# A change to a kernel

A Trainium2 kernel in raw Bass. Each change is traced through the code before it is run; then its result is given, and at the end why.

## The inputs

From the reference program:

~~~python
kernel_name = 'mk_hybrid_d1_jaxref_r8_4f3e2b'
~~~

The reference program's inputs, by name, type and shape:

~~~text
L0_attn_a_x: float32 [2, 1024, 128]
L0_attn_a_Wq1: float32 [128, 128]
L0_attn_a_Wq2: float32 [128, 128]
L0_attn_a_Wk1: float32 [128, 128]
L0_attn_a_Wk2: float32 [128, 128]
L0_attn_a_Wv: float32 [128, 256]
L0_attn_a_Wc: float32 [256, 128]
L0_attn_a_lq1: float32 [16, 8]
L0_attn_a_lk1: float32 [16, 8]
L0_attn_a_lq2: float32 [16, 8]
L0_attn_a_lk2: float32 [16, 8]
L0_attn_b_Wq: float32 [128, 1024]
L0_attn_b_Wk: float32 [128, 1024]
L0_attn_b_Wv: float32 [128, 1024]
L0_attn_b_Wo: float32 [1024, 128]
L0_attn_b_Wa: float32 [128, 16]
L0_attn_b_ba: float32 [16]
L0_ffn_router_w: float32 [8, 128]
L0_ffn_w_gate: float32 [8, 128, 512]
L0_ffn_w_up: float32 [8, 128, 512]
L0_ffn_w_down: float32 [8, 512, 128]
~~~

## The kernel

This version passes the check below. Parts that the changes do not touch are left out, as marked.

~~~python
import math
from contextlib import ExitStack
import concourse.bass as bass
from concourse import mybir
F32 = mybir.dt.float32
BF16 = mybir.dt.bfloat16
U32 = mybir.dt.uint32
ALU = mybir.AluOpType
ACT = mybir.ActivationFunctionType
AX = mybir.AxisListType
P = 128
LAMBDA_INIT = 0.8 - 0.6 * math.exp(-0.3 * (2 - 1))
# ... lines 13 to 18 left out
class Chain:
    def __init__(self, eng, sem, base=0):
        self.eng, self.sem, self.n, self.base = eng, sem, 0, base
    def link(self, ins):
        self.n += 1
        ins.then_inc(self.sem, 1)
        self.eng.wait_ge(self.sem, self.base + self.n)
# ... lines 26 to 52 left out
def diff_attention(nc, X, W3, ident, identb, io, router_w, scratch, norm, route, const, load_next):
    NB, NTOK, D, H, HS = 2, 1024, 128, 16, 8
    NT = NB * NTOK // P
# ... lines 56 to 66 left out
    with ExitStack() as ctx:
        def sb(name, shape, dt=F32):
            return ctx.enter_context(nc.sbuf_tensor(name, shape, dt))
        def sem(name):
            return nc.alloc_semaphore(name)
        NQ = 3
        half = NQ * 2 * NTOK // 2
# ... lines 74 to 78 left out
        QS, KS = (W3[:, i * half:(i + 1) * half].bitcast(BF16).rearrange("p (s h n) -> p s h n", s=NQ, h=2)
                  for i in range(2))
        g_loaded = [nc.alloc_semaphore(f"g_loaded{i}") for i in range(NQ)]
# ... lines 82 to 97 left out
        XNT, W, WVC = behind[:, 0:NTOK * NB], behind[:, 2048:2560].rearrange("p (i n) -> p i n", i=4), behind[:, 2560:2816]
# ... lines 99 to 110 left out
        with ExitStack() as c2:
# ... lines 112 to 116 left out
            XN, stats, mv = sb2("XN", [P, NT, D]), sb2("stats", [P, NT, 6]), sb2("mv", [P, NT, 2])
            ve, rstd = (sb2(n, [P, NT]) for n in ("ve", "rstd"))
# ... lines 119 to 130 left out
            wv_centred, v_done, v_taken = map(s2, ("wv_centred", "v_done", "v_taken"))
            (rows_set, mask_zero, row_step, factors_set, wr_zero, wr_ready, ln_var, ln_sd, xn_ready, xt_done, xt_copied,
             chain_s, row_done, first_ready, rest_ready, second_ready, row_ready, lsum_ready) = map(
# ... lines 134 to 138 left out
            (rw_loaded, wc_loaded, centre_set, rwc_done, rwc_copied, wct_done, wct_copied, wcr_done, wcr_copied,
             lx_done) = map(s2, ("rw_loaded", "wc_in", "centre_set", "rwc_done", "rwc_copied", "wct_done", "wct_copied",
                                  "wcr_done", "wcr_copied", "lx_done"))
            rows = [(qk, h, c) for c in range(2) for h in range(2) for qk in range(2)]
            with nc.Block() as block:
# ... lines 144 to 179 left out
                def _(pe):
                    def turn_x(q):
                        if q >= 2:
                            pe.wait_ge(xt_copied, q - 1)
                        for t in range(4 * q, 4 * q + 4):
                            pe.wait_ge(xn_ready, t + 1)
                            last = nc.tensor.transpose(tp[:, q % 2, (t % 4) * P:(t % 4 + 1) * P], XN[:, t, :], ident[:])
# ... lines 187 to 226 left out
                def _(act):
# ... lines 228 to 248 left out
                    nc.scalar.activation(WCX[:, :, P:], pv[:, 0, 0:2 * E].rearrange("p (k e) -> p k e", e=E), ACT.Copy,
                                         scale=1.0 - LAMBDA_INIT).then_inc(wcr_copied, 1)
                    deviation(1)
                    act.wait_ge(factors_set, 1)
                    for n in range(len(rows) + 1):
                        if n < len(rows):
# ... lines 255 to 257 left out
                            nc.scalar.activation(first[:, n % 3], pp[:, n % 3, :], ACT.Identity, bias=above[:, 5:6])\
                              .then_inc(first_ready, 1)
                        if n:
# ... lines 261 to 263 left out
                            nc.scalar.activation(second[:, (n - 1) % 3], rest[:, (n - 1) % 3], ACT.Copy,
                                                 scale=factor[:, rows[n - 1][0], 1:2]).then_inc(second_ready, 1)
# ... lines 266 to 272 left out
                def _(dve):
                    chain = Chain(dve, chain_s)
                    def variance(b):
# ... lines 276 to 280 left out
                        for t in range(BT * b, BT * b + BT):
                            last = nc.vector.bn_aggr(mv[:, t, :], stats[:, t, :])
                        chain.link(last)
                        nc.vector.tensor_scalar_add(ve[:, BT * b:BT * b + BT], mv[:, BT * b:BT * b + BT, 1], LN_EPS)\
                          .then_inc(ln_var, 1)
                    def reciprocal(b):
                        dve.wait_ge(ln_sd, b + 1)
                        chain.link(nc.vector.reciprocal(rstd[:, BT * b:BT * b + BT], sdev[:, BT * b:BT * b + BT]))
                    def normalise(q):
                        for t in range(4 * q, 4 * q + 4):
                            nc.vector.tensor_scalar(XN[:, t, :], X[:, t, :], mv[:, t, 0:1], rstd[:, t:t + 1],
# ... lines 292 to 343 left out
        with ExitStack() as c2:
# ... lines 345 to 368 left out
            (wc_scaled, eps_set, pool_sq, c_step, tp_done, tp_free, y_ready, sq_ready, var_ready, sd_ready, rs_ready,
             yn_ready, yn_last, yt_done, ynt_ready, oc_done, x_added) = map(
# ... lines 371 to 379 left out
            (unit_done, values_taken, p0_ready, dve_rest, xf_ready, pool_rest, p1_ready, p2_ready, vpad, ones_set, lexp_ready,
             lam_step) = map(s2, ("a_unit_done", "a_values_taken", "a_p0_ready", "a_dve_rest", "a_xf_ready", "a_pool_rest",
                                  "a_p1_ready", "a_p2_ready", "a_vpad", "a_ones_set", "a_lexp_ready", "a_lam_step"))
            tri_step = s2("tri_step")
            const_s, s1_done, s1_free, m_rows, m_part, mdve = map(
                s2, ("b_const", "s1_done", "s1_free", "m_rows", "m_part", "mdve"))
            s2_done, exp_done, mask_done, pv_done, pv_free = map(
# ... lines 387 to 435 left out
            with nc.Block() as block:
                @block.sync
                def _(sp):
                    sp.wait_ge(const_s, 1)
                    def m_store(g):
                        sp.wait_ge(s1_free, slot_of["turn", g, 0] + 1)
                        for a, base in enumerate(HALF):
                            for t in range(2):
                                sp.dma_start(QS[base + KR + t:base + KR + t + 1, g % NQ]
# ... lines 445 to 455 left out
                    for g in range(1, G):
# ... lines 457 to 460 left out
                        if g + 2 < G:
# ... lines 462 to 464 left out
                            load_operands(sp, g + 2, (g + 2) % NQ)
# ... lines 466 to 468 left out
                def _(pe):
                    def max_slot(n):
                        kind, g, i = slots[n]
                        s, b = g % NQ, n % 2
# ... lines 473 to 478 left out
                        if i == 0:
                            if g:
                                pe.wait_ge(g_loaded[s], len(range(g, 0, -NQ)) * NLOAD)
# ... lines 482 to 508 left out
                    def score_pair(g, i, h):
                        s, pieces = g % NQ, t2[i]
# ... lines 511 to 519 left out
                    def value_step(g, n, part):
# ... lines 521 to 527 left out
                        for i, kb, shift, col, end in spans:
                            mid = min(max(col + cut - done, col), end)
                            done += end - col
                            if mid > col:
                                parts[0].append((i, kb, shift, col, mid))
                            if end > mid:
                                parts[1].append((i, kb, shift, mid, end))
# ... lines 535 to 545 left out
                        for m, (i, kb, shift, col, end) in enumerate(parts[part]):
                            last = m == len(parts[part]) - 1 and (part == 1 or not parts[1])
                            for u in range(U):
                                slot = ((g * N2 + i) * U + u) % NPB
                                ins = nc.tensor.matmul(PV[32 * u:32 * u + 32, shift + col:shift + end],
# ... lines 551 to 652 left out
                def _(act):
# ... lines 654 to 681 left out
                    for n in range(G * N2):
                        g, i = divmod(n, N2)
                        for u in range(U):
# ... lines 685 to 696 left out
                            nc.scalar.activation(PB[:, j % NPB, :], S2[:, j % 3, :], ACT.Exp, scale=SC).then_inc(exp_done, 1)
                    def deviation(lo, hi):
                        act.wait_ge(var_ready, hi)
                        nc.scalar.activation(sd[:, lo:hi], var[:, lo:hi], ACT.Sqrt, scale=1.0 / 16, bias=eps[:])\
# ... lines 701 to 728 left out
                def _(pool):
                    nc.gpsimd.memset(KS[:, 1:NQ].rearrange("p s h n -> p (s h n)").bitcast(U32), TWO_BF16_ONES)\
# ... lines 731 to 939 left out
    NT = 16
# ... lines 941 to 950 left out
    E, NT, SLOTS = Router.E, Router.NT, Router.SLOTS
# ... lines 952 to 958 left out
    NT, SLOTS = Router.NT, Router.SLOTS
# ... lines 960 to 972 left out
    E, NT, SLOTS = Router.E, Router.NT, Router.SLOTS
# ... lines 974 to 1093 left out
    iv, NT = lists["iv"], Router.NT
# ... lines 1095 to 1123 left out
def moe(nc, tag, X, W3, ident, scratch, norm, route, const, statistics_done, deviations_done, experts_loaded, loads, store=None, follow=None,
        ready=None, later_choice=False):
    E, FF, NT, SLOTS = Router.E, Router.FF, Router.NT, Router.SLOTS
# ... lines 1127 to 1129 left out
    NQ, TQ = 4, 4
# ... lines 1131 to 1139 left out
    with ExitStack() as ctx:
        def sb(name, shape, dt=F32):
            return ctx.enter_context(nc.sbuf_tensor(f"{tag}_{name}", shape, dt))
# ... lines 1143 to 1146 left out
        stats, mv, sd, rstd, shift = norm["stats"], norm["mv"], norm["sd"], sb("rstd", [P, NT]), sb("shift", [P, HT])
# ... lines 1148 to 1166 left out
        GB = sb("GB", [P, 2, 2, TQ, P]) if follow is None else follow["GB"]
# ... lines 1168 to 1172 left out
        (step_done, var_ready, sd_ready, scale_ready, shift_ready, xn_ready, xn_late, rca_done, rcb_done, far_ready,
         far_turned) = sems(
            "step_done var_ready sd_ready scale_ready shift_ready xn_ready xn_late rca_done rcb_done far_ready far_turned")
# ... lines 1176 to 1189 left out
        weighted, first_added, second_added, summed, sums_step = sems("weighted first_added second_added summed sums_step")
# ... lines 1191 to 1194 left out
        def quarter(q):
            return slice(TQ * q, TQ * q + TQ)
        def result_rows(k, q):
            return YD[k * NTOK:(k + 1) * NTOK, :].rearrange("(p t) d -> p t d", t=NT)[:, quarter(q), :]
# ... lines 1199 to 1201 left out
        def results_in(eng, k):
            all_stored(eng, SLOTS)
            for q in range(2):
                eng.dma_start(GB[:, q, k], result_rows(k, 2 + q)).then_inc(gathered[q][k], 16)
        def gathers_upto(s):
            return EARLY if s < LISTED else min(s + 9, SLOTS)
        with nc.Block() as block:
            @block.sync
            def _(sp):
                def rows_out(q, ready, count):
                    sp.wait_ge(ready, count)
                    sp.dma_start(XD[q * TQ * P:(q + 1) * TQ * P, :].rearrange("(t p) d -> p t d", p=P),
                                 (XNL if q >= 2 else XNE)[:, quarter(q % 2), :]).then_inc(xn_stored[q // 2], 16)
# ... lines 1215 to 1230 left out
                if store is not None:
                    for q in range(2):
                        sp.wait_ge(summed, q + 1)
# ... lines 1234 to 1267 left out
            def _(pe):
# ... lines 1269 to 1335 left out
                def next_rows_turn(q):
                    for j in range(TQ):
                        pe.wait_ge(next_rows, TQ * q + j + 1)
                        last = nc.tensor.transpose(GP[:, q, j * P:(j + 1) * P], follow["XN"][:, TQ * q + j, :], ident[:])
# ... lines 1340 to 1349 left out
            def _(act):
                def deviations(lo, hi):
                    nc.scalar.activation(sd[:, lo:hi], mv[:, lo:hi, 1], ACT.Sqrt, bias=norm["eps"][:]).then_inc(sd_ready, 1)
                def early_rows():
                    act.wait_ge(shift_ready, 1)
                    for t in range(HT):
                        nc.scalar.activation(XNE[:, t, :], X[:, t, :], ACT.Identity, scale=rstd[:, t:t + 1],
                                             bias=shift[:, t:t + 1]).then_inc(xn_ready, 1)
# ... lines 1358 to 1388 left out
                for s in range(SLOTS):
# ... lines 1390 to 1394 left out
                    if s == WEIGHTS:
                        act.wait_ge(far_ready, 1)
                        nc.scalar.activation(far_turn[:], far[:], ACT.Tanh, scale=0.5).then_inc(far_turned, 1)
                def weigh(q):
                    act.wait_ge(gathered[q][1], 16)
                    for t in range(TQ):
                        tile = TQ * (2 + q) + t
                        nc.scalar.activation(GB[:, q, 1, t], GB[:, q, 1, t], ACT.Copy,
                                             scale=wts[:, 1, tile:tile + 1]).then_inc(weighted, 1)
# ... lines 1404 to 1407 left out
                else:
                    act.wait_ge(next_moments, 2)
                    nc.scalar.activation(sd[:, 0:HT], mv[:, 0:HT, 1], ACT.Sqrt, bias=norm["eps"][:]).then_inc(next_deviations, 1)
                    act.wait_ge(next_shifted, 1)
                    for t in range(HT):
                        nc.scalar.activation(follow["XN"][:, t], X[:, t], ACT.Identity, scale=rstd[:, t:t + 1],
                                             bias=shift[:, t:t + 1]).then_inc(next_rows, 1)
# ... lines 1415 to 1418 left out
            def _(dve):
                chain = Chain(dve, step_done)
                def scale(n, lo, hi, early):
                    dve.wait_ge(sd_ready, n)
                    last = nc.vector.reciprocal(rstd[:, lo:hi], sd[:, lo:hi])
                    last.then_inc(scale_ready, 1)
                    dve.wait_ge(scale_ready, n)
                    if early:
                        nc.vector.scalar_tensor_tensor(out=shift[:], in0=mv[:, 0:HT, 0], scalar=-1.0, in1=rstd[:, 0:HT], op0=ALU.mult,
                                                       op1=ALU.mult).then_inc(shift_ready, 1)
                def distances():
                    chain.link(nc.vector.tensor_tensor(far[:], top[:, :, 1], top[:, :, 0], ALU.subtract))
                    nc.vector.tensor_tensor(far[:], far[:], rstd[:], ALU.mult).then_inc(far_ready, 1)
# ... lines 1432 to 1436 left out
                def moments(lo, hi):
                    for t in range(lo, hi):
                        last = nc.vector.bn_aggr(mv[:, t], stats[:, t])
                    last.then_inc(var_ready, 1)
                def late_rows(lo, hi):
                    for t in range(lo, hi):
                        nc.vector.tensor_scalar(XNL[:, t - HT], X[:, t], mv[:, t, 0:1], rstd[:, t:t + 1], ALU.subtract, ALU.mult)\
# ... lines 1444 to 1446 left out
                if ready is None:
                    scale(1, 0, statistics_done, True)
# ... lines 1449 to 1476 left out
                if statistics_done < NT:
                    scale(2, statistics_done, NT, False)
                elif ready is not None:
                    scale(1, 0, NT, False)
# ... lines 1481 to 1503 left out
                def early_sums(t):
# ... lines 1505 to 1507 left out
                    for k, added in ((0, first_added), (1, second_added)):
# ... lines 1509 to 1511 left out
                        if k == 0:
                            dve.wait_ge(first_added, t + 2)
                def early_moments(t):
# ... lines 1515 to 1518 left out
                    for u in range(t, t + 4):
                        last = nc.vector.bn_aggr(mv[:, u], stats[:, u])
                    last.then_inc(next_moments, 1)
                def next_scales():
                    dve.wait_ge(next_deviations, 1)
                    nc.vector.reciprocal(rstd[:, 0:HT], sd[:, 0:HT]).then_inc(next_scaled, 1)
                    dve.wait_ge(next_scaled, 1)
                    dve.wait_ge(next_moments, 2)
                    nc.vector.scalar_tensor_tensor(out=shift[:], in0=mv[:, 0:HT, 0], scalar=-1.0, in1=rstd[:, 0:HT], op0=ALU.mult,
# ... lines 1528 to 1564 left out
                for q in range(2 if follow is None else 0):
                    dve.wait_ge(gathered[q][0], 16)
                    for t in range(TQ):
                        tile = TQ * (2 + q) + t
                        last = nc.vector.scalar_tensor_tensor(out=X[:, tile, :], in0=GB[:, q, 0, t],
# ... lines 1570 to 1572 left out
                    dve.wait_ge(weighted, TQ * q + TQ)
                    dve.wait_ge(sums_step, q + 1)
                    nc.vector.tensor_tensor(X[:, quarter(2 + q), :], X[:, quarter(2 + q), :], GB[:, q, 1], ALU.add)\
                      .then_inc(summed, 1)
def decay_attention(nc, X, ident, weights, LR, norm, route, front, ready):
    NQ, TQ = 4, 4
    XNT, GB, gathered, wts, WAX, ba, XN = (front[k] for k in ("XNT", "GB", "gathered", "wts", "WAX", "ba", "XN"))
    NT, CPS, D, H, DH = 16, 8, 128, 16, 64
# ... lines 1581 to 1583 left out
    with ExitStack() as ctx:
        def sb(name, shape, dt=F32):
            return ctx.enter_context(nc.sbuf_tensor("d_" + name, shape, dt))
        def sem(name):
            return nc.alloc_semaphore("d_" + name)
        WQ, WK, WV, WOX, w_loaded = weights
        E = Router.E
        LX, lg = route["LX"], route["lg"]
        triu = sb("triu", [P, P])
        gate_d = sb("gate", [P, 4])
        LTS = sb("LTS", [P, 2, P])
        LQ = sb("LQ", [P, 2, H, P])
        ones = sb("ones", [P, P])
        la, L, nL, eL, wk = (sb(n, [P, NT, H]) for n in ("la", "L", "nL", "eL", "wk"))
        dec = sb("dec", [P, NT, HP])
        S = sb("S", [P, HP, 2, VW])
        V1 = sb("V1", [P, 2, H, VW])
        xc = sb("xc", [P, 2, P])
        etmp = sb("etmp", [P, 4, 512])
        enegs = sb("enegs", [P, 2, 512])
        Kn = sb("Kn", [P, 2, H * DH])
        QT = sb("QT", [P, 2, HP, P])
        KT = sb("KT", [P, 2, HP, P])
        KS = sb("KS", [P, 2, H * DH])
        SD = sb("SD", [P, HP, 2, VW])
        DM = sb("DM", [P, 4, 2, 2, P])
        WB = sb("WB", [P, 2, 2, 2, P])
        ox = sb("ox", [P, 4, VW])
# ... lines 1612 to 1618 stand in the diff
            return slice(TQ * q, TQ * q + TQ)
        def opens(t):
            return t % CPS == 0
        def carried(t, k=0):
            return 4 * (t - (t + CPS - 1) // CPS) + (0 if opens(t) else k)
        rd = sb("rd", [P, H])
        YN = sb("YN", [P, H * DH])
        YTS = sb("YTS", [P, HP, P])
        def psum(name, shape):
            return ctx.enter_context(nc.psum_tensor("d_" + name, shape, F32))
        PA, AT = psum("PA", [P, 2, 512]), psum("AT", [P, 2, 512])
        OI, OX = psum("OI", [P, 512]), psum("OX", [P, 512])
        TR, SU = psum("TR", [P, 4, P]), psum("SU", [P, 512])
        names = ("xc_ready", "proj_done", "elu_done", "v_done", "exp_done", "yt_done", "yt_copied", "kt_done",
                 "kt_copied", "at_done", "expd_done", "neg_done", "w_done", "inter_done", "intra_done",
                 "ox_ready", "comb_done", "rd_step", "rd_ready", "yn_done", "wo_done", "x_added", "su_done", "ks_done",
                 "sd_done", "supd_done", "masked", "stats_done", "moments_done")
        (xc_ready, proj_done, elu_done, v_done, exp_done, yt_done, yt_copied, kt_done,
         kt_copied, at_done, expd_done, neg_done, w_done, inter_done, intra_done,
         ox_ready, comb_done, rd_step, rd_ready, yn_done, wo_done, x_added, su_done, ks_done,
         sd_done, supd_done, masked, stats_done, moments_done) = map(sem, names)
        ROWS_TURNED = (AT[:, 0], AT[:, 1], AT[:, 0], AT[:, 1])
        ZP, LP, LTOT, LTP = OX, SU[:, 0:NT * H], TR[:].rearrange("p j n -> p (j n)")[:, 0:NT * H], AT[:, 0]
        LAST_TURNED = (TR[:].rearrange("p j n -> p (j n)"), PA[:, 1])
        LAST_OUT, LAST_YTS = PA[:, 0], KT[:, NT % 2]
        last_yn, last_turned, last_copied, last_out = map(sem, ("last_yn", "last_turned", "last_copied", "last_out"))
        LR0 = (AT[:, 1], OI[:])
        laB = KS[:, 1].rearrange("p (h n) -> p h n", n=P)
        first_values = (SU[:], TR[:].rearrange("p j n -> p (j n)"))
        lq_loaded = [sem(f"lq_loaded{b}") for b in range(2)]
        lab_ready, rows_done, best_d = map(sem, ("lab_ready", "rows_done", "best"))
        (const_d, ez_ready, lz_ready, la_ready, l_done, rem_ready, l_ready, e_ready,
         lt_done, lt_copied, lt_stored, nl_ready, cut_ready) = map(
            sem, ("const", "ez_ready", "lz_ready", "la_ready", "l_done",
                  "rem_ready", "l_ready", "e_ready", "lt_done", "lt_copied", "lt_stored", "nl_ready", "cut_ready"))
        (weighted, first_added, summed, front_step, moments_ready, dev_ready, scale_ready, rows_ready, rows_turned,
# ... lines 1655 to 1661 stand in the diff
        FIRST_MARKED = 2 * CPS + 3 * 2
        list_step, counted, guessed, root_step, moved, early_rows, rows_stored, lists_read = map(
            sem, ("list_step", "counted", "guessed", "root_step", "moved", "early_rows", "rows_stored", "lists_read"))
        def constants():
            nc.gpsimd.memset(ones[:], 1.0).then_inc(const_d, 1)
            nc.gpsimd.memset(triu[:], 1.0).then_inc(const_d, 1)
            nc.gpsimd.wait_ge(const_d, 2)
            nc.gpsimd.affine_select(out=triu[:], in_=triu[:], compare_op=ALU.is_ge, fill=0.0, base=0,
                                    pattern=[[1, P]], channel_multiplier=-1).then_inc(const_d, 1)
            nc.gpsimd.memset(V1[:, :, :, DH:VW], 1.0).then_inc(const_d, 1)
            nc.gpsimd.memset(S[:], 0.0).then_inc(const_d, 1)
        with nc.Block() as block:
            @block.sync
            def _(sp):
                sp.wait_ge(lt_copied, 1)
                sp.dma_start(LR.rearrange("(g t) h n -> (t h) g n", g=2), LTS[:]).then_inc(lt_stored, 16)
                sp.wait_ge(lt_stored, 16)
                for t in range(NT):
                    if t >= 2:
                        sp.wait_ge(expd_done, (t - 1) * 4)
                    lo = HG if t == 0 else 0
                    sp.dma_start(LQ[:, t % 2, lo:].rearrange("p h n -> p (h n)"),
                                 LR[t, lo:].rearrange("h n -> (h n)").partition_broadcast(P)).then_inc(lq_loaded[t % 2], 16)
# ... lines 1685 to 1692 left out
            def _(pe):
# ... lines 1694 to 1700 left out
                            pe.wait_ge(elu_done, n * 4 + (c - 1))
                        project_natural(b, c, WK, c)
                def values(n, b, c):
                    pe.wait_ge(elu_done, n * 4 + (c + 1))
                    project_natural(b, c, WV, c)
                def queries(n, b, c):
                    pe.wait_ge(v_done, n * 2 + (c + 1))
                    for j in range(4):
                        hp = 4 * c + j
                        last = nc.tensor.matmul(PA[:, c, j * P:(j + 1) * P], WQ[:, hp * P:(hp + 1) * P], xc[:, b],
                                                start=True, stop=True)
                    last.then_inc(proj_done, 1)
                def keys_turn(n, b, c):
                    if c:
                        pe.wait_ge(kt_copied, n * 2 + 1)
                    else:
                        pe.wait_ge(elu_done, n * 4 + 2)
                        if from_(n, 2):
                            pe.wait_ge(yt_copied, (n - 1) * 2)
                        elif n == 1:
                            pe.wait_ge(v_done, 2)
                    for j in range(4):
                        hp = 4 * c + j
                        last = nc.tensor.transpose(TR[:, j], Kn[:, b, hp * P:(hp + 1) * P], ident[:])
# ... lines 1725 to 1731 stand in the diff
                    if q == NQ - 2:
                        pe.wait_ge(turned_copied, 1)
                    elif q == NQ - 1:
                        pe.wait_ge(last_turned_copied, 1)
                    for t in range(TQ * q, TQ * q + TQ):
                        last = nc.tensor.matmul(ZP[:, t * HE:(t + 1) * HE], XNT[:, t * P:(t + 1) * P], WAX[:],
                                                start=True, stop=True)
                    if q == NQ - 1:
                        last.then_inc(z_done, 1)
                def rows_of_first(g):
                    for h in range(4):
                        last = nc.tensor.matmul(LR0[g][:, h * P:(h + 1) * P], laB[:, 4 * g + h], triu[:], start=True, stop=True)
                    last.then_inc(rows_done, 1)
                def decays_summed():
                    laf = la[:].rearrange("p t h -> p (t h)")
                    nc.tensor.matmul(LP, triu[:], laf, start=True, stop=True).then_inc(l_done, 1)
                    rows_of_first(0)
                    nc.tensor.matmul(LTOT, ones[:], laf, start=True, stop=True).then_inc(l_done, 1)
                def rows_of_decays():
                    pe.wait_ge(l_ready, 1)
                    for g in range(2):
                        last = nc.tensor.transpose(LTP[:, g * P:(g + 1) * P],
                                                   L[:, CPS * g:CPS * g + CPS].rearrange("p t h -> p (t h)"), ident[:])
                    last.then_inc(lt_done, 1)
# ... lines 1756 to 1929 left out
                pe.wait_ge(last_turned_copied, 1)
# ... lines 1931 to 1951 left out
            def _(act):
                def exp_(n, k, j, done=None):
# ... lines 1954 to 1958 left out
                    nc.scalar.activation(enegs[:, k % 2], PA[:, j % 2], ACT.Relu, scale=-1.0).then_inc(neg_done, 1)
                    act.wait_ge(neg_done, n * 4 + (k + 1))
                    nc.scalar.activation(etmp[:, k], enegs[:, k % 2], ACT.Exp, scale=-1.0).then_inc(exp_done, 1)
# ... lines 1962 to 1978 left out
                def exp_decay(t, b, i):
# ... lines 1980 to 1983 left out
                    for j in range(4):
                        h = 4 * i + j
                        last = nc.scalar.activation(DM[:, i, j % 2, j // 2], LQ[:, b, h], ACT.Exp, bias=nL[:, t, h:h + 1])
                    last.then_inc(expd_done, 1)
                def weigh_results(q):
                    act.wait_ge(gathered[q - 2][1], 16)
                    for t in range(TQ):
                        nc.scalar.activation(GB[:, q - 2, 1, t], GB[:, q - 2, 1, t], ACT.Copy,
                                             scale=wts[:, 1, TQ * q + t:TQ * q + t + 1]).then_inc(weighted, 1)
                def deviations(ts):
                    act.wait_ge(moments_ready, 2)
                    nc.scalar.activation(sd[:, ts], mv[:, ts, 1], ACT.Sqrt, bias=norm["eps"][:]).then_inc(dev_ready, 1)
# ... lines 1996 to 1999 left out
                def first_neg(k):
                    act.wait_ge(proj_done, k + 1)
                    nc.scalar.activation(enegs[:, k], PA[:, k], ACT.Relu, scale=-1.0).then_inc(neg_done, 1)
                def first_exp(k):
                    act.wait_ge(neg_done, k + 1)
                    nc.scalar.activation(etmp[:, k], enegs[:, k % 2], ACT.Exp, scale=-1.0 if k < 2 else 1.0).then_inc(exp_done, 1)
# ... lines 2006 to 2008 left out
                def decays():
# ... lines 2010 to 2013 left out
                    nc.scalar.activation(lz[:], ez[:], ACT.Ln, bias=ones[:, 0:1]).then_inc(lz_ready, 1)
                def first_exp_decay(g):
                    act.wait_ge(rows_done, g + 1)
                    act.wait_ge(nl_ready, 1)
                    for j in range(4):
                        h = 4 * g + j
                        last = nc.scalar.activation(DM[:, g, j % 2, j // 2], LR0[g][:, j * P:(j + 1) * P], ACT.Exp,
                                                    bias=nL[:, 0, h:h + 1])
# ... lines 2022 to 2030 left out
                def rows_of_sequence(lo, hi):
                    act.wait_ge(moved, 1)
                    for t in range(lo, hi):
                        nc.scalar.activation(ready["rows"][:, t], X[:, t], ACT.Identity, scale=tmp["root"][:, t:t + 1],
                                             bias=tmp["shift"][:, t:t + 1]).then_inc(early_rows, 1)
                def step(t, b, last=False):
                    first = isinstance(t, int) and t == 0
                    n, nb = t + 1, 1 - b
                    if not first:
                        exp_decay(t, b, 1)
                    if t in (CPS + 5, CPS + 6):
                        rows_of_sequence(4 * (t - CPS - 5), 4 * (t - CPS - 4))
                    if not last:
                        exp_(n, 0, 0)
                        exp_(n, 1, 1)
                    exp_decay(t, b, 2)
                    for c in range(2):
                        if not last:
                            v_copy(n, nb, c)
                        if not first:
                            yt_copy(t - 1, c)
                    exp_decay(t, b, 3)
                    if not last:
                        for c in range(2):
                            kt_copy(n, nb, c)
                            exp_(n, 2 + c, 4 + c)
                        exp_decay(n, nb, 0)
                weigh_results(2)
                weigh_results(3)
# ... lines 2060 to 2065 stand in the diff
                turned_copy(2)
                first_kt_copy(0)
                first_kt_copy(1)
                first_exp(2)
                first_exp(3)
                decays()
                nc.scalar.activation(gone[:, 1:2], ident[:, 0:1], ACT.Exp)
                first_exp_decay(0)
                factors()
                first_exp_decay(1)
                step(0, 0)
                step(1, 1)
                over_pairs(act, 2, NT - 1, step)
                step(NT - 1, (NT - 1) % 2, last=True)
                for c in range(2):
                    act.wait_ge(last_turned, c + 1)
                    nc.scalar.activation(LAST_YTS[:, 4 * c:4 * c + 4].rearrange("p k n -> p (k n)"), LAST_TURNED[c], ACT.Copy)\
                      .then_inc(last_copied, 1)
                act.wait_ge(moments_done, NT - 2)
                nc.scalar.activation(norm["sd"][:, 0:NT - 2], norm["mv"][:, 0:NT - 2, 1], ACT.Sqrt, bias=norm["eps"][:])
            @block.gpsimd
            def _(pool):
                def x_copy(n, b):
                    if from_(n, 2):
                        pool.wait_ge(proj_done, (n - 1) * 6)
                    if n // TQ == NQ - 2:
                        pool.wait_ge(turned_copied, 1)
# ... lines 2093 to 2098 stand in the diff
                    nc.gpsimd.affine_select(out=DM[:, i].rearrange("p a r n -> p (a r) n"),
                                            in_=DM[:, i].rearrange("p a r n -> p (a r) n"),
                                            compare_op=ALU.is_ge, fill=0.0, base=0,
                                            pattern=[[0, 4], [1, P]], channel_multiplier=-1).then_inc(masked, 1)
                def keys_decayed(t, b):
                    pool.wait_ge(elu_done, t * 4 + 2)
                    if from_(t, 2):
                        pool.wait_ge(su_done, (t - 1) * 2)
                    nc.gpsimd.tensor_tensor(KS[:, b].rearrange("p (h v) -> p h v", v=DH),
                                            Kn[:, b].rearrange("p (h v) -> p h v", v=DH),
                                            wk[:, bass.ds(t, 1), :].rearrange("p o h -> p (o h)").unsqueeze(2)
                                            .to_broadcast([P, H, DH]), ALU.mult).then_inc(ks_done, 1)
                def state_decayed(t, c):
                    if from_(t, 1):
                        pool.wait_ge(supd_done, t * 2 + (c - 1))
                    q = slice(4 * c, 4 * c + 4)
                    nc.gpsimd.tensor_tensor(SD[:, q].rearrange("p k h v -> p k (h v)"),
                                            S[:, q].rearrange("p k h v -> p k (h v)"),
                                            dec[:, bass.ds(t, 1), q].rearrange("p o h -> p (o h)").unsqueeze(2)
                                            .to_broadcast([P, 4, 2 * VW]), ALU.mult).then_inc(sd_done, 1)
                def divide(t, b):
                    pool.wait_ge(rd_ready, t + 1)
                    if from_(t, 1):
                        pool.wait_ge(yt_done, t * 2)
# ... lines 2123 to 2145 left out
                    first = isinstance(t, int) and t == 0
                    mask(t, 1)
                    if not first:
                        divide(t - 1, 1 - b)
                    if not last:
                        state_decayed(t, 1)
                    if t == CPS + 2:
                        roots(0, 1)
                    mask(t, 2)
                    if last:
                        gathers(0, ready["early"] // 2)
                    if t < NT - 2:
                        keys_decayed(t + 1, 1 - b)
                    if t == CPS + 2:
                        roots(1, 3)
                    mask(t, 3)
                    if t < NT - 2:
                        state_decayed(t + 1, 0)
                    if copy:
                        x_copy(t + 2, b)
                    if not last:
                        mask(t + 1, 0)
                    else:
                        gathers(ready["early"] // 2, ready["early"])
# ... lines 2170 to 2175 stand in the diff
                pool.wait_ge(e_ready, 4)
                keys_decayed(0, 0)
                step(0, 0)
                step(1, 1)
                over_pairs(pool, 2, NT - 2, step)
                step(NT - 2, (NT - 2) % 2, copy=False)
                step(NT - 1, (NT - 1) % 2, last=True, copy=False)
            @block.vector
            def _(dve):
                def elu(n, k, j, dst):
                    dve.wait_ge(exp_done, n * 4 + (k + 1))
                    nc.vector.scalar_tensor_tensor(out=dst, in0=PA[:, j % 2], scalar=0.0, in1=etmp[:, k], op0=ALU.max,
                                                   op1=ALU.add).then_inc(elu_done, 1)
                def elu_keys(n, b):
                    if from_(n, 2):
                        dve.wait_ge(kt_done, (n - 1) * 2)
                        dve.wait_ge(ks_done, n - 1)
                    for c in range(2):
                        elu(n, c, c, Kn[:, b, c * 512:(c + 1) * 512])
                def elu_queries(n, b):
                    if from_(n, 2):
                        if carried(n - 1):
                            dve.wait_ge(inter_done, carried(n - 1))
# ... lines 2199 to 2273 left out
                def guess():
                    ts = slice(0, CPS)
                    dve.wait_ge(moments_done, CPS)
                    places.link(nc.vector.tensor_scalar(tmp["half"], mv[:, ts, 1], LN_EPS, None, ALU.add))
# ... lines 2278 to 2287 left out
                def lists_inside(t):
# ... lines 2289 to 2297 left out
                    elif t == CPS + 4:
                        dve.wait_ge(root_step, 12)
                        nc.vector.scalar_tensor_tensor(out=tmp["shift"], in0=mv[:, 0:CPS, 0], scalar=-1.0, in1=tmp["root"],
                                                       op0=ALU.mult, op1=ALU.mult).then_inc(moved, 1)
                        marks(1)
                        lanes(1)
                    elif t == CPS + 5:
                        marks(0)
                        lanes(0)
                    elif t == CPS + 6:
                        make_sources(nc, places, lists, tmp["token"], 0, ready["early"], ready["sourced"])
                        first_experts(nc, places, lists, tmp["sover"], tmp["sef"], ready["early"], ready["etab_ready"])
                    elif t == CPS + 7:
                        make_targets(nc, places, lists, tmp["row"], tmp["empty"], 0, ready["early"], ready["targeted"])
                        nc.vector.tensor_copy(tmp["turn"], tmp["half"]).then_inc(lists_read, 1)
                fronts = Chain(dve, front_step)
                def add_first(q):
                    dve.wait_ge(gathered[q - 2][0], 16)
                    for t in range(TQ * q, TQ * q + TQ):
                        last = nc.vector.scalar_tensor_tensor(out=X[:, t, :], in0=GB[:, q - 2, 0, t % TQ],
                                                              scalar=wts[:, 0, t:t + 1], in1=X[:, t, :], op0=ALU.mult,
                                                              op1=ALU.add)
                    last.then_inc(first_added, 1)
                def add_second(q):
                    dve.wait_ge(weighted, TQ * (q - 1))
                    dve.wait_ge(first_added, q - 1)
                    nc.vector.tensor_tensor(X[:, quarter(q), :], X[:, quarter(q), :], GB[:, q - 2, 1], ALU.add)\
                      .then_inc(summed, 1)
                def row_moments(q):
                    dve.wait_ge(summed, q - 1)
                    for t in range(TQ * q, TQ * q + TQ):
                        last = nc.vector.bn_stats(stats[:, t], X[:, t])
                    fronts.link(last)
                    for t in range(TQ * q, TQ * q + TQ):
                        last = nc.vector.bn_aggr(mv[:, t], stats[:, t])
                    last.then_inc(moments_ready, 1)
                def late_rows():
                    late = slice(2 * TQ, NT)
                    dve.wait_ge(dev_ready, 1)
# ... lines 2337 to 2343 stand in the diff
                    dve.wait_ge(proj_done, (1, 2, 4, 5)[k])
                    dve.wait_ge(exp_done, k - 1)
                    nc.vector.tensor_scalar(enegs[:, k % 2], PA[:, k % 2], 0.0, None, ALU.min).then_inc(neg_done, 1)
                def last_turned_copy():
                    dve.wait_ge(rows_turned, 2)
                    nc.vector.tensor_copy(XNT[:, (NQ - 1) * TQ * P:], ROWS_TURNED[NQ - 1]).then_inc(last_turned_copied, 1)
                def decay_terms():
                    zr = ZP[:, 0:NT * HE].rearrange("p (t h) -> p t h", h=HE)
                    dve.wait_ge(z_done, 1)
                    nc.vector.tensor_tensor(zz[:], zr[:, :, 0:H], ba[:].unsqueeze(1).to_broadcast([P, NT, H]), ALU.add)\
                      .then_inc(z_step, 1)
                    dve.wait_ge(z_step, 1)
                    nc.vector.scalar_tensor_tensor(out=mz[:], in0=zz[:], scalar=-1.0, in1=zz[:], op0=ALU.mult, op1=ALU.min)\
                      .then_inc(mz_ready, 1)
                    nc.vector.tensor_tensor(LX[:], zr[:, :, H:], sd[:].unsqueeze(2).to_broadcast([P, NT, E]), ALU.mult)\
                      .then_inc(z_taken, 1)
                def decays():
                    dve.wait_ge(lz_ready, 1)
                    nc.vector.scalar_tensor_tensor(out=la[:], in0=zz[:], scalar=0.0, in1=lz[:], op0=ALU.min,
                                                   op1=ALU.subtract).then_inc(la_ready, 1)
                def first_logs(g):
                    nc.vector.tensor_copy(laB[:, 4 * g:4 * g + 4], la[:, 0, 4 * g:4 * g + 4].unsqueeze(2).to_broadcast([P, 4, P]))\
                      .then_inc(lab_ready, 1)
                def sums_of_decays():
# ... lines 2368 to 2388 left out
                def moments(t):
                    dve.wait_ge(stats_done, t + 1)
                    nc.vector.bn_aggr(norm["mv"][:, t], norm["stats"][:, t]).then_inc(moments_done, 1)
# ... lines 2392 to 2408 left out
                        choose(t - 2)
                    lists_inside(t)
                    combine(t, b, 2)
                    weigh(t, 3)
                    if not last:
                        elu_queries(n, nb)
                    if t >= 2 and (t - 2) % 4 == 3:
                        mark_experts(nc, choices, route, t - 5, 4)
                    if last:
                        last_outputs(t, b, 0)
                    combine(t, b, 3)
                    if last:
                        last_outputs(t, b, 1)
                    else:
                        reciprocals(t, b)
                        weigh(n, 0)
                    if not first:
                        add_out(t - 1)
                def first_values_copy(c):
                    dve.wait_ge(proj_done, 3 if c == 0 else 6)
                    nc.vector.tensor_copy(V1[:, 0, 8 * c:8 * c + 8, 0:DH],
                                          first_values[c].rearrange("p (h v) -> p h v", v=DH)).then_inc(v_done, 1)
                dve.wait_ge(front["first_loaded"], 16 * 3)
                fronts.link(nc.vector.tensor_scalar_add(ba[:], ba[:], front["shift"]))
# ... lines 2433 to 2439 stand in the diff
                elu(0, 0, 0, Kn[:, 0, 0:512])
                last_turned_copy()
                elu(0, 1, 1, Kn[:, 0, 512:1024])
                dve.wait_ge(const_d, 4)
                first_values_copy(0)
                first_neg(2)
                decay_terms()
                first_neg(3)
                elu(0, 2, 4, QT[:, 0, 0:4].rearrange("p k q -> p (k q)"))
                elu(0, 3, 5, QT[:, 0, 4:8].rearrange("p k q -> p (k q)"))
                first_values_copy(1)
                decays()
                dve.wait_ge(la_ready, 1)
                first_logs(0)
                first_logs(1)
                sums_of_decays()
                rows_copy()
                cut()
                weigh(0, 0)
                step(0, 0)
                step(1, 1)
                over_pairs(dve, 2, NT - 1, step)
                step(NT - 1, (NT - 1) % 2, last=True)
                statistics(NT - 2)
# ... lines 2464 to 2470 left out
def program(nc, io, out, upto="all"):
    NT = 16
    with ExitStack() as ctx:
        X = ctx.enter_context(nc.sbuf_tensor("X", [P, NT, P], F32))
        W3 = ctx.enter_context(nc.sbuf_tensor("W3", [P, 3 * Router.E * Router.FF], F32))
# ... lines 2476 to 2480 left out
        norm = {n: ctx.enter_context(nc.sbuf_tensor("norm_" + n, shape, F32)) for n, shape in
                (("stats", [P, NT, 6]), ("mv", [P, NT, 2]), ("sd", [P, NT]), ("eps", [P, 1]))}
# ... lines 2483 to 2511 left out
        XNT = ctx.enter_context(nc.sbuf_tensor("d_XNT", [P, NT * P], F32))
# ... lines 2513 to 2516 left out
        WAX, ba = (between.enter_context(nc.sbuf_tensor("d_" + n, [P, k], F32)) for n, k in
                   (("WAX", 16 + Router.E), ("ba", 16)))
        wts = between.enter_context(nc.sbuf_tensor("m1_wts", [P, 2, NT], F32))
        gathered = [[ctx.enter_context(nc.semaphore(f"m1_gathered{q}{k}")) for k in range(2)] for q in range(2)]
        n = Router.E * Router.FF
        GB = W3[:, 0:n // 2].rearrange("p (q k t d) -> p q k t d", q=2, k=2, t=4)
        XN = W3[:, n:n + NT * P].rearrange("p (t d) -> p t d", d=P)
# ... lines 2524 to 2558 left out
        for k, shape in (("ranks", [P, (HT + 1) * E]), ("half", [P, HT]), ("root", [P, HT]), ("turn", [P, HT]), ("shift", [P, HT]),
# ... lines 2560 to 2562 left out
        decay_front = {"XNT": XNT, "WAX": WAX, "WOX": WOX, "ba": ba, "shift": 2.0, "wts": wts, "GB": GB, "XN": XN,
# ... lines 2564 to 2601 left out
~~~

## The check

Each version is built for the chip and then run in the instruction-level simulator with its race detector on. The run must end, and the outputs must be finite and agree with the reference within bounds. A version can fail by a data race, a semaphore race, a deadlock, NaN or inf, wrong values, a read of memory that it has not written, or a refusal by the build. The simulator fills memory that was never written with NaN and refuses most reads of bytes that still belong to an earlier tile.

## Change 1, to the kernel above

~~~diff
--- before.py
+++ after.py
@@ -1612,7 +1612,7 @@
         O = sb("O", [P, 2, H, VW])
         zz, mz, ez = (sb(n, [P, NT, H]) for n in ("zz", "mz", "ez"))
         rem, lz = mz, la
-        rstd, gone = sb("rstd", [P, NT]), sb("gone", [P, 2])
+        rstd, shift, gone = sb("rstd", [P, NT]), sb("shift", [P, TQ]), sb("gone", [P, 2])
         sd, mv, stats = norm["sd"], norm["mv"], norm["stats"]
         HE = H + E
         def quarter(q):
@@ -1655,7 +1655,7 @@
          turned_copied, z_done, z_step, z_taken, mz_ready) = map(
             sem, ("weighted", "first_added", "summed", "front_step", "moments_ready", "dev_ready", "scale_ready", "rows_ready",
                   "rows_turned", "turned_copied", "z_done", "z_step", "z_taken", "mz_ready"))
-        last_turned_copied = sem("last_turned_copied")
+        last_turned_copied, shift_ready, last_rows = map(sem, ("last_turned_copied", "shift_ready", "last_rows"))
         lists, tmp = ready["lists"], ready["tables"]
         COUNTS = SU[:, 256 + 16:256 + 16 + (CPS + 1) * E]
         SOURCES = SU[:, 256 + 16:256 + 16 + 3 * ready["slots"]]
@@ -1725,7 +1725,7 @@
                     last.then_inc(kt_done, 1)
                 def rows_turn(q):
                     for j in range(TQ):
-                        pe.wait_ge(rows_ready, TQ * (q - 2) + j + 1)
+                        pe.wait_ge(rows_ready if q < NQ - 1 else last_rows, j + 1)
                         last = nc.tensor.transpose(ROWS_TURNED[q][:, j * P:(j + 1) * P], XN[:, TQ * q + j, :], ident[:])
                     last.then_inc(rows_turned, 1)
                 def decay_logits(q):
@@ -2060,6 +2060,10 @@
                 first_neg(0)
                 first_neg(1)
                 deviations(slice(2 * TQ, NT))
+                act.wait_ge(shift_ready, 1)
+                for t in range(NT - TQ, NT):
+                    nc.scalar.activation(XN[:, t], X[:, t], ACT.Identity, scale=rstd[:, t:t + 1],
+                                         bias=shift[:, t - NT + TQ:t - NT + TQ + 1]).then_inc(last_rows, 1)
                 nc.scalar.activation(gone[:, 0:1], ident[:, 0:1], ACT.Exp)
                 first_exp(0)
                 first_exp(1)
@@ -2093,6 +2097,11 @@
                     elif n // TQ == NQ - 1:
                         pool.wait_ge(last_turned_copied, 1)
                     nc.gpsimd.tensor_copy(xc[:, b], XNT[:, bass.ds(n * P, P)]).then_inc(xc_ready, 1)
+                def add_second(q):
+                    pool.wait_ge(weighted, TQ * (q - 1))
+                    pool.wait_ge(first_added, q - 1)
+                    nc.gpsimd.tensor_tensor(X[:, quarter(q), :], X[:, quarter(q), :], GB[:, q - 2, 1], ALU.add)\
+                      .then_inc(summed, 1)
                 def mask(t, i):
                     pool.wait_ge(expd_done, t * 4 + (i + 1))
                     nc.gpsimd.tensor_tensor(gate_d[:, i:i + 1], ident[:, 0:1], ident[:, 0:1], ALU.add)
@@ -2170,6 +2179,7 @@
                 x_copy(0, 0)
                 constants()
                 x_copy(1, 1)
+                add_second(NQ - 1)
                 mask(0, 0)
                 pool.wait_ge(cut_ready, 4)
                 state_decayed(0, 0)
@@ -2337,7 +2347,9 @@
                     nc.vector.reciprocal(rstd[:, late], sd[:, late]).then_inc(scale_ready, 1)
                     dve.wait_ge(scale_ready, 1)
                     dve.wait_ge(moments_ready, 2)
-                    for t in range(2 * TQ, NT):
+                    nc.vector.scalar_tensor_tensor(out=shift[:], in0=mv[:, quarter(NQ - 1), 0], scalar=-1.0,
+                                                   in1=rstd[:, quarter(NQ - 1)], op0=ALU.mult, op1=ALU.mult).then_inc(shift_ready, 1)
+                    for t in range(2 * TQ, NT - TQ):
                         nc.vector.tensor_scalar(XN[:, t], X[:, t], mv[:, t, 0:1], rstd[:, t:t + 1], ALU.subtract, ALU.mult)\
                           .then_inc(rows_ready, 1)
                 def first_neg(k):
@@ -2433,7 +2445,6 @@
                 add_first(2)
                 add_first(3)
                 add_second(2)
-                add_second(3)
                 row_moments(2)
                 row_moments(3)
                 late_rows()
~~~

### Trace

1. The diff, hunk by hunk.
   - Hunk 1 adds the SBUF tensor `shift` [P, TQ], which is [128, 4] F32 or 16 bytes per partition.
   - Hunk 2 adds the semaphores `shift_ready` and `last_rows`.
   - Hunk 3: `rows_turn(q)` on PE waits on `rows_ready` for q=2 and on `last_rows` for q=3, both with count `j + 1`.
   - Hunk 4: ACT, after `deviations(...)`, waits `shift_ready` 1 and writes XN tiles 12..15 from X, incrementing `last_rows` four times.
   - Hunk 5 defines `add_second` on Pool. It reads X and GB, writes X and increments `summed`.
   - Hunk 6: Pool calls `add_second(NQ - 1)`, that is q=3, after `x_copy(1, 1)`.
   - Hunk 7: DVE `late_rows` writes `shift`, increments `shift_ready`, and normalises only tiles 8..11.
   - Hunk 8 removes `add_second(3)` from DVE.

2. New operands. `shift` is written by `scalar_tensor_tensor(out=shift[:], in0=mv[:, quarter(NQ - 1), 0], ..., in1=rstd[:, quarter(NQ - 1)])`. `quarter(3)` is 12:16, so input and output widths are all 4. The ACT index `t - NT + TQ` gives 0,1,2,3 for t=12..15, in range. The value is rstd*X - mean*rstd, the same row as (X - mean)*rstd. Pool operands X and GB (a view of W3) are both SBUF; no PSUM operand reaches Pool. The 16 bytes are small growth. These operands are legal and the formula is right.

3. PE counts. Before, q=2 waited for `rows_ready` 1..4 and q=3 for 5..8. Now DVE increments `rows_ready` for t=8..11, giving 4 in all, and ACT gives `last_rows` 1..4 for t=12..15. For q=3, j=0 waits for `last_rows` 1 (tile 12) and j=3 waits for 4 (tile 15). Each wait is met by the matching row, since ACT is strict FIFO and each row carries its own increment. The counts agree.

4. Is there a cycle through the ACT wait? ACT runs `deviations`, which waits `moments_ready` 2 and increments `dev_ready`. DVE `late_rows` waits `dev_ready` 1, computes the reciprocal, waits `scale_ready` 1 and `moments_ready` 2, then writes `shift`. None of those needs an ACT instruction behind the new wait. `first_neg(0)` and `first_neg(1)` on ACT precede it and need only `proj_done` 1 and 2. DVE's `first_neg(2)` waits `exp_done` 1, which ACT gives after its row work. DVE reaches `shift_ready` earlier in its stream. No cycle appears here.

5. Does ACT read settled data? `shift_ready` comes from an instruction issued after DVE waited `scale_ready` 1 (rstd complete) and `moments_ready` 2 (mv complete). X tiles 12..15 were finished when DVE passed `summed` 2 in `row_moments(3)`, which precedes `shift_ready`. ACT's bias and scale are therefore complete. The XN tiles 12..15 have no other writer in the printed lines. This part closes on `act.wait_ge(shift_ready, 1)`.

6. Could Pool stall? Its stream begins `x_copy(0, 0)`, `constants()`, `x_copy(1, 1)`, `add_second(3)`. For n=0 and 1 the conditions `from_(n, 2)`, `n // TQ == 2` and `== 3` are all false, so no wait on DVE stands there. `constants` waits only on its own `const_d` 2. `add_second(3)` waits `weighted` 8, which `weigh_results(2)` and `(3)` supply, and `first_added` 2, supplied by DVE's `add_first(2)` and `(3)`. DVE later waits `const_d` 4, whose instructions precede the Pool addition. No deadlock.

7. Inputs of the Pool addition. X quarter 3 was written by `add_first(3)`, whose last instruction takes `first_added` to 2. GB[:, 1, 1] was scaled by ACT, with `weighted` reaching 8 at its fourth tile. Both are covered by the two waits. DVE's `add_second(2)` touches X quarter 2 and GB[:, 0, 1], disjoint bytes. Contention for the SBUF port shared by Pool and DVE affects time only.

8. Now the semaphore `summed`. Before, DVE was its only source: `add_second(2)` gave 1 and `add_second(3)` gave 2 in queue order. The waits are `dve.wait_ge(summed, q - 1)`, so 1 in `row_moments(2)` and 2 in `row_moments(3)`. After the change the two sources are:
   - DVE `add_second(2)`: waits `weighted` 4 and `first_added` 1, then increments `summed`.
   - Pool `add_second(3)`: waits `weighted` 8 and `first_added` 2, then increments `summed`.

   Does anything make the Pool increment come after the DVE one? `first_added` 2 comes from `add_first(3)`, which stands before `add_second(2)` in the DVE stream. `weighted` 8 comes from ACT alone. Neither depends on the completion of DVE's `add_second(2)`. Pool waits for nothing else from DVE. The two increments are unordered.

9. Consequence by values. Suppose `weighted` is already 8 when `add_first(3)` ends. Then `first_added` goes to 2, and both additions may start. If Pool completes first, `summed` becomes 1 while DVE's `add_second(2)` is still running. `row_moments(2)` then passes `summed` 1 and issues `bn_stats(stats[:, 8], X[:, 8])` on data whose own addition has not signalled. The Trainium skill (VectorE page) says the DRAIN does not make a same-engine read after write safe without a semaphore, so queue order does not rescue it. The other outcome, DVE first, meets the same wait with the intended increment. Thus one wait, `summed` >= 1, can be met by either of two increments.

10. Is this like `neg_done`, which also has ACT and DVE sources in the passing code? There, ACT's `first_neg(0)` and `(1)` come before its `first_exp`, and DVE's `first_neg(2)` waits `exp_done` 1 and `first_neg(3)` waits `exp_done` 2. The increments are tied into an order by those waits. `summed` has no such tie, so the comparison gives no cover.

11. The wait `summed` >= 2 in `row_moments(3)` needs both increments and is sound. Quarter 3 is therefore complete before its statistics. In timing, Pool is about 2x slower on a two-input elementwise operation, so DVE will probably finish first and values would probably be right. A detector that judges order rather than timing still sees the ambiguous `summed` 1.

12. Weighing. The split of the rows, the new counts, the operands and the lack of a cycle hold. The fault is at the first `row_moments(2)` wait, with unordered increments from DVE and Pool on every schedule. A data race on X quarter 2 exists only as the consequence of the wait being met by the wrong increment, so the semaphore race ranks first. Wrong values are merely possible on an unlikely timing. The forecast is a failure by a semaphore race on `summed`.

Verdict before the run: it fails with a semaphore race (chance of passing: 5 in 100).

### Result

The version failed with a semaphore race.

~~~text
SemaphoreRace: DVE (I-16727) waits for semaphore $175 d_summed >= 1, which can be met by DVE (I-16725) (incremented it to 1) and also by Pool (I-16278) (incremented it to 2): on hardware the wait may pass after either.
~~~

## Trying a fix

Steps 8 and 9 found this fault. DVE I-16725 is `add_second(2)`, Pool I-16278 is `add_second(3)`, and I-16727 belongs to the `d_summed >= 1` wait of `row_moments(2)`. The simulated run counted DVE's increment to 1 first. The repair tried here puts Pool's increment behind DVE's.

~~~diff
--- before.py
+++ after.py
@@ -2100,4 +2100,5 @@
                 def add_second(q):
                     pool.wait_ge(weighted, TQ * (q - 1))
+                    pool.wait_ge(summed, q - 2)
                     pool.wait_ge(first_added, q - 1)
                     nc.gpsimd.tensor_tensor(X[:, quarter(q), :], X[:, quarter(q), :], GB[:, q - 2, 1], ALU.add)\
~~~

Pool now waits for `summed` 1, which only DVE's addition can supply, so its own increment follows the one that `row_moments(2)` counts. The wait for 2 still needs both, and the total stays 2 for any left-out reader. DVE's `add_second(2)` needs nothing from Pool, so no cycle appears. The remaining risk is a fault hidden behind this one, likely only in left-out lines that reuse X, GB or XN. Chance of passing: 88 in 100.

The patched version passed the check.

The run confirms that `pool.wait_ge(summed, q - 2)` removes the ambiguity at `summed` 1 and builds no deadlock in the simulator; the patched version was not run on a chip. It cures the fault with more order than needed: Pool's addition keeps its engine but now starts only after DVE's `add_second(2)`, so the overlap of those two additions is given up. It can still overlap `row_moments(2)`. As far as the printed lines show, a separate semaphore for Pool's addition, waited for in `row_moments(3)`, would keep that overlap; left-out readers of `summed` would need the same care.

## Why change 1 failed

Where all increments are equal, as here, a wait for at least a count names its producer only if every increment it does not count is ordered after the wait or after the increments that it counts. Before the change both additions stood in the DVE queue, so FIFO order gave the first increment to quarter 2.

On a chip the wait can pass early, though no run shows wrong values there. If Pool finishes first, `bn_stats` on X tile 8 starts without a completion wait on the addition that DVE issued just before.

The trace in hindsight. The forecast was right. Step 8 decided it, by finding the two sources of `summed` and no order between them. Step 9 named the wait at value 1 that the message reports, and step 11 rightly cleared the wait at 2.

Step 6 rests on `from_`, whose definition is left out, when it calls `from_(n, 2)` false for n=0 and 1. The patched version keeps the row split, the operands and Pool's two waits, and adds a third. Its run supports the closings of steps 2 to 5 and 7 in the simulator, and that of step 6 with the third wait added. Step 11's guess that DVE finishes first agrees with the counts 1 and 2 in the message. The early-Pool order of step 9 was not run.

To carry over. When one of several instructions that raise a shared semaphore by the same amount moves to another engine, check every wait below the full count: unless each increment that the wait does not count is ordered after the wait or after the increments that it counts, the lower value no longer tells which one arrived.
